# A change to a kernel

A Trainium2 kernel in Tile for eight cores. Each change is traced through the code before it is run; then its result is given, and at the end why.

## The inputs

From the reference program:

~~~python
kernel_name = 'mk_adaln_d1_jaxref_r8_1c12f7'
~~~

The reference program's inputs, by name, type and shape, before any split over the cores:

~~~text
L0_attn_hidden_states: bfloat16 [4, 512, 256]
L0_attn_Wq: bfloat16 [2048, 256]
L0_attn_bq: bfloat16 [2048]
L0_attn_Wk: bfloat16 [2048, 256]
L0_attn_bk: bfloat16 [2048]
L0_attn_Wv: bfloat16 [2048, 256]
L0_attn_bv: bfloat16 [2048]
L0_attn_Wo: bfloat16 [256, 2048]
L0_attn_bo: bfloat16 [256]
L0_ffn_W_fc: bfloat16 [1024, 256]
L0_ffn_W_proj: bfloat16 [256, 1024]
L0_c: bfloat16 [4, 256]
L0_wmod: bfloat16 [256, 1536]
~~~

## The kernel

This version passes the check below.

~~~python
import numpy as np
import ml_dtypes
from concourse import mybir
import concourse.bass as bass
from concourse.libnrt import (
    PhysicalAddress,
    get_dma_mask_from_physical,
    logical_to_physical_core_id,
)
from concourse.masks import make_identity
F = mybir.dt.float32
B = mybir.dt.bfloat16
A = mybir.AluOpType
AF = mybir.ActivationFunctionType
X = mybir.AxisListType.X
POOL = mybir.EngineType.Pool
PSUM = bass.MemoryType.PSUM
SC = 128.0 ** -0.5
CHUNKS = [(0, 1), (2, 3)]
ACT = mybir.EngineType.Activation
DVE = mybir.EngineType.DVE
PE = mybir.EngineType.PE
def input_shard_spec():
    all8 = ("core_a", "core_b", "hbm")
    bat = ("core_a", "core_b")
    return {
        "L0_attn_hidden_states": (bat, None, None),
        "L0_c": (bat, None),
        "L0_attn_Wq": ("hbm", None),
        "L0_attn_Wk": ("hbm", None),
        "L0_attn_Wv": ("hbm", None),
        "L0_attn_bq": ("hbm",),
        "L0_attn_bk": ("hbm",),
        "L0_attn_bv": ("hbm",),
        "L0_attn_Wo": (None, "hbm"),
        "L0_ffn_W_fc": (all8, None),
        "L0_ffn_W_proj": (None, all8),
    }
ORDER = """
TW11:T EXP:S TW00:T XN3:V F5:T XN1:V STB:G ETW11:V MOD:T ETW00:S XN2:V TW01:T XN0:V BIAS:T M1:V ETW01:S TA0:V HT0:T F3:T EH0:S HT1:T BQ:V F3:T EH1:V
TW10:T TB0:V TW20:T ETW10:S PJ01:T ETW20:S TA1:V TC0:G PJ11:T RAW010:S TB1:V RAW011:S TW30:T TC1:V TW21:T RAW110:S RT010:G RT011:V PJ10:T RAW111:S
ETW21:V ETW30:V GT:T RAW101:S RT110:V RAW100:S TT:T RT111:G GA:V TW31:T ETT:S PJ20:T ETW31:V GN:S RT101:V WV1:T RAW200:S GB:V RT100:G WO1:T RAW201:S
RO11:V PJ31:T EWV1:S GC:V RT201:V PJ30:T RAW310:S AG:G RO10:V RAW311:S GBO:G WV0:T RT200:V RAW301:S PJ00:T BB0:G RT311:V RAW300:S EWV0:V BB1:G PJ21:T
RAW001:S RT300:V RT301:G RAW000:S RT310:V WO0:T RAW211:S RT000:V VP1:T RAW210:S EWO0:V RT001:G VP0:T RT211:V EVP1:S RO00:V EVP0:S VP2:T RO20:V W20:V
RO31:G VP3:T RO30:V EVP2:S W21:V EVP3:S S_4:T RO01:V RT210:G F2:T EWO1:V S_0:T M_4:V BE:T X_4:S M_0:V F1:T RO21:V S_10:T X_0:S EBE:V F10:T R_4:V
M_10:V N_4:G S_1:T R_0:V X_10:S N_0:V T_0:T M_1:V S_2:T ET_0:S R_10:V N_10:V X_1:S C_0_0:T M_2:V T_4:T T_10:T EC_0_0:S R_1:V ET_4:V S_9:T X_2:S N_1:V
C_4_0:T M_9:V T_1:T F8:T ET_1:V X_9:S EC_4_0:V S_5:T R_2:V ET_10:V N_2:G C_1_0:T M_5:V S_6:T EC_1_0:S R_9:V C_10_0:T X_5:S M_6:V N_9:G T_2:T EC_10_0:V
X_6:S S_3:T ET_2:V R_5:V C_2_2:T M_3:V N_5:G S_7:T EC_2_2:V X_3:S T_9:T R_6:V M_7:V C_2_0:T N_6:G T_5:T EC_2_0:S S_8:T ET_9:S ET_5:V O01:T R_3:V M_8:V
X_7:S N_3:V O00:T X_8:S X00:V R_7:V N_7:V C_5_0:T ES0:V T_3:T SQ:S EC_5_0:V SW0:G T_7:T R_8:V ET_3:V C_9_0:T N_8:V T_6:T EC_9_0:S ET_7:V C_3_0:T X10:V
T_8:T ET_6:V EC_3_0:S LN0:V C_7_0:T F4:T ET_8:V EC_7_0:S LR0:G C_6_0:T X20:V F3:T EC_6_0:S HP00:T HP01:T C_8_0:T H200:V H201:S UP01:T EC_8_0:S UP00:T
RL01:S O10:T RL00:V HQ01:V HQ00:V O11:T ES1:S SW1:G FO0:T X01:V X11:V GP0:T LN1:V MS0:V LR1:S MR0:G LRI1:V X21:V FIN0:V HP11:T HP10:T H211:S H210:V
SEND0:G UP11:T UP10:T RL11:S F2:T RL10:S HQ11:V UP13:T HQ10:G UP12:T RL13:V F7:T RL12:S HQ13:V HQ12:V GP1:T FO1:T MS1:V MR1:S MRI1:V FIN1:V SEND1:G
"""
def _tables():
    d = np.arange(0, 128, 2, dtype=np.float32)
    inv = (1.0 / (np.float32(10000.0) ** (d / np.float32(128)))).astype(np.float32)
    fr = inv[:, None] * np.arange(512, dtype=np.float32)[None, :]
    cs = np.stack([np.cos(fr), np.sin(fr)], 1)
    cs = np.concatenate([cs, cs], 0).astype(ml_dtypes.bfloat16)
    sel = np.zeros((2, 128, 2), np.float32)
    sel[0, :, 0] = 1.0
    sel[1, :, 1] = 1.0
    return cs, sel
def kernel(tc, ins, outs):
    nc = tc.nc
    V, S, G, T = nc.vector, nc.scalar, nc.gpsimd, nc.tensor
    cs_np, sel_np = _tables()
    cs_d = nc.inline_tensor(cs_np, name="rope_tab")
    sel_d = nc.inline_tensor(sel_np, name="half_sel")
    x_d = ins["L0_attn_hidden_states"]
    Wq, Wk, Wv, Wo = (ins["L0_attn_W" + n] for n in "qkvo")
    bq, bk, bv, bo = (ins["L0_attn_b" + n] for n in "qkvo")
    Wfc, Wpj = ins["L0_ffn_W_fc"], ins["L0_ffn_W_proj"]
    c_d, wm_d = ins["L0_c"], ins["L0_wmod"]
    with (
        tc.tile_pool(name="const", bufs=1) as cp,
        tc.tile_pool(name="work", bufs=2) as wp,
        tc.tile_pool(name="pss", bufs=2, space=PSUM) as pS,
        tc.tile_pool(name="psp", bufs=2, space=PSUM) as pP,
        tc.tile_pool(name="psc", bufs=1, space=PSUM) as pC,
    ):
        x_sb = cp.tile([128, 4, 256], B, name="x_sb")
        x_r = x_d[0].rearrange("(c p) i -> p c i", p=128)
        cT = cp.tile([128, 2], B, name="cT")
        rows = cp.tile([24, 128], B, name="rows")
        wm = cp.tile([128, 2, 1536], B, name="wm")
        wm_r = wm_d[:, :].rearrange("(k p) j -> p k j", p=128)
        wqk = [cp.tile([128, 8, 256], B, name=n) for n in ("wq", "wk")]
        wv = cp.tile([128, 8, 256], B, name="wv")
        wo = cp.tile([128, 2, 1024], B, name="wo")
        wq_r = Wq[:, :].rearrange("(h d) i -> d h i", d=128)
        wk_r = Wk[:, :].rearrange("(h d) i -> d h i", d=128)
        wv_r = Wv[:, :].rearrange("(h d) i -> d h i", d=128)
        cs = cp.tile([128, 2, 512], B, name="cs")
        wfc = cp.tile([128, 256], B, name="wfc")
        wpj = cp.tile([128, 2, 128], B, name="wpj")
        bo_b = cp.tile([128, 256], B, name="bo_b")
        hbT = T.partition_id() % 2
        hbG = G.partition_id() % 2
        jnk = cp.tile([1, 2], F, name="jnk")
        wz = cp.tile([128, 128], B, name="wz")
        V.memset(jnk[:], 1.0)
        V.memset(wz[:], 0.0)
        S.activation(jnk[:, 0:1], jnk[:, 1:2], AF.Exp)
        nc.sync.dma_start(out=x_sb[:, 0:2], in_=x_r[:, 0:2])
        nc.scalar.dma_start(out=cT[:], in_=c_d[0].rearrange("(k p) -> p k", p=128), allow_slow_non_contiguous=True)
        nc.sync.dma_start(out=x_sb[:, 2:4], in_=x_r[:, 2:4])
        nc.scalar.dma_start(out=wqk[1][:, 0:4], in_=wk_r[:, 0:4])
        nc.sync.dma_start(out=wqk[0][:, 0:4], in_=wq_r[:, 0:4])
        nc.sync.dma_start(out=wm[:, :, 0:512], in_=wm_r[:, :, 0:512])
        nc.sync.dma_start(out=wfc[:], in_=Wfc[:, :])
        nc.sync.dma_start(out=wpj[:], in_=Wpj[:, :].rearrange("(k p) h -> p k h", p=128))
        nc.sync.dma_start(out=cs[:], in_=cs_d[:])
        nc.sync.dma_start(out=wqk[0][:, 4:8], in_=wq_r[:, 4:8])
        nc.sync.dma_start(out=wqk[1][:, 4:8], in_=wk_r[:, 4:8])
        nc.sync.dma_start(out=wv[:], in_=wv_r)
        nc.sync.dma_start(out=wm[:, :, 512:1536], in_=wm_r[:, :, 512:1536])
        nc.sync.dma_start(out=bo_b[:], in_=bo[:].rearrange("(o j) -> o j", o=1).to_broadcast([128, 256]))
        nc.sync.dma_start(out=wo[:], in_=Wo[:, :].rearrange("(k p) o -> p k o", p=128))
        every = cp.tile([128, 8, 512], B, name="every")
        recv = cp.tile([128, 2, 256], B, name="recv")
        fin = cp.tile([128, 2, 8, 256], B, name="fin")
        with (
            tc.manual_schedule(engines={PE, ACT, DVE, POOL}),
            tc.collective(replica_groups=[list(range(8))], shared_outs=[every[:], recv[:], fin[:]], sems=5) as cc,
        ):
            s_w, s_x, s_f = cc.sems[0], cc.sems[1:3], cc.sems[3:5]
            D = {}
            def task(name, *a):
                def deco(f):
                    D[name] = lambda e: f(e, *a)
                    return f
                return deco
            def copy(e, out, in_):
                {"V": V.tensor_copy, "S": S.copy, "G": G.tensor_copy}[e](out, in_)
            def affine(e, out, in_, scale, bias):
                if e == "S":
                    S.activation(out, in_, AF.Identity, bias=bias, scale=scale)
                else:
                    V.tensor_scalar(out, in_, scale, bias, A.mult, A.add)
            def tt(e, *a):
                (V if e == "V" else G).tensor_tensor(*a)
            hf = cp.tile([128, 4], F, name="hf")
            idt = cp.tile([128, 128], B, name="idt")
            msk = cp.tile([128, 128], B, name="msk")
            one1 = cp.tile([1, 128], B, name="one1")
            make_identity(nc, idt[:])
            for r0, bb in ((0, bq), (8, bk), (16, bv)):
                nc.gpsimd.dma_start(out=rows[r0 : r0 + 8, :], in_=bb[:].rearrange("(h d) -> h d", d=128))
            G.memset(hf[:], -0.5)
            G.memset(msk[:], 0.0)
            G.affine_select(out=msk[:], in_=msk[:], pattern=[[-1, 128]], compare_op=A.is_ge, fill=-1.0e9, base=0, channel_multiplier=1)
            G.memset(fin[:, :, 1:8].bitcast(F), 0.0)
            V.memset(one1[:], 1.0)
            def warm(n):
                wz_ps = pC.tile([128, 256], F, name="wz_ps", tag="op")
                for _ in range(n):
                    T.matmul(wz_ps[:, 0:128], wz[:], wz[:], start=True, stop=True)
            ce = cp.tile([128, 2], F, name="ce")
            sT = cp.tile([128, 2], B, name="sT")
            sTb = cp.tile([128, 2, 128], B, name="sTb")
            st = cp.tile([128, 4, 6], F, name="st")
            mv = cp.tile([128, 4, 2], F, name="mv")
            rs = cp.tile([128, 4], F, name="rs")
            nb = cp.tile([128, 4], F, name="nb")
            eps = cp.tile([128, 2], F, name="eps")
            V.memset(eps[:, 0:1], 1e-5)
            V.memset(eps[:, 1:2], 1.1920928955078125e-07)
            xn = cp.tile([128, 4, 256], B, name="xn")
            warm(36)
            S.activation(ce[:], cT[:], AF.Exp, scale=-1.0)
            for c in range(4):
                V.bn_stats(st[:, c], x_sb[:, c])
            for c in range(4):
                V.bn_aggr(mv[:, c], st[:, c])
            S.activation(rs[:], mv[:, :, 1], AF.Sqrt, bias=eps[:, 0:1])
            V.tensor_scalar(ce[:], ce[:], 1.0, None, A.add)
            V.reciprocal(ce[:], ce[:])
            V.tensor_tensor(sT[:], ce[:], cT[:], A.mult)
            V.reciprocal(rs[:], rs[:])
            V.scalar_tensor_tensor(nb[:], mv[:, :, 0], -1.0, rs[:], A.mult, A.mult)
            def xnorm(e, c):
                affine(e, xn[:, c], x_sb[:, c], rs[:, c : c + 1], nb[:, c : c + 1])
            for c in range(4):
                task(f"XN{c}", c)(xnorm)
            @task("EXP")
            def _(e):
                S.activation(jnk[:, 0:1], jnk[:, 1:2], AF.Exp)
            @task("SQ")
            def _(e):
                S.activation(jnk[:, 0:1], jnk[:, 1:2], AF.Sqrt)
            wT = cp.tile([128, 4, 2, 2, 2, 2, 64], B, name="wT")
            wvT = cp.tile([128, 2, 1024], B, name="wvT")
            woT = cp.tile([128, 8, 256], B, name="woT")
            t = {}
            def tw(e, p, wi):
                tp = t["tw", p, wi] = pP.tile([128, 2, 2, 2, 64], B, name="tp", tag="ptp")
                for k in range(2):
                    for h in range(2):
                        T.transpose(tp[:, k, h].rearrange("p a b -> p (a b)"), wqk[wi][:, 2 * p + h, 128 * k : 128 * k + 128], idt[:])
            def e_tw(e, p, wi):
                for k in range(2):
                    copy(e, wT[:, p, wi, k].rearrange("p two h d -> p h two d"), t["tw", p, wi][:, k])
            def wvt(e, half):
                tp = t["wv", half] = pP.tile([128, 2, 4, 128], B, name="tp", tag="ptp")
                for k in range(2):
                    for h in range(4):
                        T.transpose(tp[:, k, h], wv[:, 4 * half + h, 128 * k : 128 * k + 128], idt[:])
            def e_wvt(e, half):
                copy(e, wvT[:, :, 512 * half : 512 * half + 512], t["wv", half][:].rearrange("p k h d -> p k (h d)"))
            qk = cp.tile([128, 4, 2, 2, 512], B, name="qk")
            v_sb = cp.tile([128, 4, 1024], B, name="v_sb")
            hT = cp.tile([128, 2, 512], B, name="hT")
            m1 = cp.tile([128, 4], F, name="m1")
            bqk = cp.tile([128, 2, 8], F, name="bqk")
            bqs = cp.tile([128, 2, 8], F, name="bqs")
            bvb = cp.tile([128, 8], B, name="bvb")
            def pj(e, p, two):
                if ("raw", p) not in t:
                    for n in ("raw", "t1", "t2"):
                        t[n, p] = wp.tile([128, 2, 2, 512], B, name=n, tag=n, bufs=4)
                ps = t["pj", p, two] = pS.tile([128, 2, 512], F, name="pj", tag="sp")
                for wi in range(2):
                    for k in range(2):
                        T.matmul(ps[:, wi], wT[:, p, wi, k, two].rearrange("p h d -> p (h d)"), hT[:, k], start=(k == 0), stop=(k == 1))
            def raw(e, p, two, wi):
                out, in_ = t["raw", p][:, two, wi], t["pj", p, two][:, wi]
                if wi == 0:
                    affine(e, out, in_, SC, bqs[:, two, p : p + 1])
                elif e == "S":
                    S.activation(out, in_, AF.Identity, bias=bqk[:, two, 4 + p : 5 + p])
                else:
                    V.tensor_scalar(out, in_, bqk[:, two, 4 + p : 5 + p], None, A.add)
            def rt(e, p, two, n):
                tt(e, t[("t1", "t2")[n], p][:, two], t["raw", p][:, two], cs[:, n : n + 1].to_broadcast([128, 2, 512]), A.mult)
            def ro(e, p, two):
                tt(e, qk[:, p, two], t["t1", p][:, two], t["t2", p][:, 1 - two], A.add if two else A.subtract)
            def vp(e, c):
                ps = t["vp", c] = pS.tile([128, 2, 512], F, name="pv", tag="sp")
                for half in range(2):
                    for k in range(2):
                        T.matmul(ps[:, half], hT[:, k, 128 * c : 128 * c + 128], wvT[:, k, 512 * half : 512 * half + 512], start=(k == 0), stop=(k == 1))
            def e_vp(e, c):
                copy(e, v_sb[:, c], t["vp", c][:].rearrange("p a b -> p (a b)"))
            for p in range(4):
                for wi in range(2):
                    task(f"TW{p}{wi}", p, wi)(tw)
                    task(f"ETW{p}{wi}", p, wi)(e_tw)
                    for two in range(2):
                        task(f"RAW{p}{two}{wi}", p, two, wi)(raw)
                        task(f"RT{p}{two}{wi}", p, two, wi)(rt)
                for two in range(2):
                    task(f"PJ{p}{two}", p, two)(pj)
                    task(f"RO{p}{two}", p, two)(ro)
                task(f"VP{p}", p)(vp)
                task(f"EVP{p}", p)(e_vp)
            for half in range(2):
                task(f"WV{half}", half)(wvt)
                task(f"EWV{half}", half)(e_wvt)
            @task("BIAS")
            def _(e):
                m_ps = t["m"] = pC.tile([128, 256], F, name="m_ps", tag="cx")
                for two in range(2):
                    for hh in range(2):
                        T.matmul(m_ps[64 * hh : 64 * hh + 64, 16 + 8 * two : 24 + 8 * two], rows[:, 64 * two : 64 * two + 64], idt[0:24, hh:16:2], start=True, stop=True)
                T.matmul(m_ps[:, 32:40], rows[:], idt[0:24, 16:24], start=True, stop=True)
            @task("MOD")
            def _(e):
                m_ps = t["mod"] = pC.tile([128, 256], F, name="mod", tag="op")
                for j in range(4):
                    for k in range(2):
                        T.matmul(m_ps[:, j : j + 1], wm[:, k, 128 * j : 128 * j + 128], sT[:, k : k + 1], start=(k == 0), stop=(k == 1))
            def ht(e, k):
                t["h", k] = pP.tile([128, 512], B, name="h_ps", tag="ptp")
                for c in range(4):
                    T.transpose(t["h", k][:, 128 * c : 128 * c + 128], xn[:, c, 128 * k : 128 * k + 128], idt[:])
            @task("M1")
            def _(e):
                V.tensor_copy(m1[:, 0:2], t["mod"][:, 0:2])
                V.tensor_scalar(m1[:, 2:4], t["mod"][:, 2:4], 1.0, None, A.add)
            for k in range(2):
                task(f"HT{k}", k)(ht)
                @task(f"EH{k}", k)
                def _(e, k):
                    affine(e, hT[:, k], t["h", k][:], m1[:, 2 + k : 3 + k], m1[:, k : k + 1])
            @task("BQ")
            def _(e):
                mb = t["m"][:, 16:32].rearrange("p (a b) -> p a b", a=2)
                V.tensor_copy(bqk[:], mb)
                V.tensor_scalar(bqs[:], mb, SC, None, A.mult)
                V.tensor_copy(bvb[:], t["m"][:, 32:40])
            @task("STB")
            def _(e):
                copy(e, sTb[:], sT[:, :, None].to_broadcast([128, 2, 128]))
            tern = cp.tile([128, 2, 256], B, name="tern")
            mine = cp.tile([128, 512], B, name="mine")
            src = (wfc[:], wpj[:].rearrange("p k h -> p (k h)"))
            g4 = lambda a: a.rearrange("p (g e) -> p g e", g=4)
            def tern_a(e, n):
                s4 = wp.tile([128, 4], F, name="s4", tag="s4")
                sb = t["sb", n] = wp.tile([128, 4], B, name="sb4", tag="sb4")
                th = t["th", n] = wp.tile([128, 2, 4], F, name="th", tag="th")
                V.tensor_reduce(s4[:], g4(src[n]), X, A.add, apply_absolute_value=True)
                V.tensor_scalar(sb[:], s4[:], 1.0 / 64.0, 1e-8, A.mult, A.max)
                V.tensor_scalar(th[:, 0], sb[:], 0.501953125, None, A.mult)
                V.tensor_scalar(th[:, 1], sb[:], -0.501953125, None, A.mult)
            def tern_b(e, n):
                pos = t["pos", n] = wp.tile([128, 256], B, name="pos", tag="pos")
                neg = t["neg", n] = wp.tile([128, 256], B, name="neg", tag="neg")
                th = t["th", n]
                V.tensor_tensor(g4(pos[:]), g4(src[n]), th[:, 0, :, None].to_broadcast([128, 4, 64]), A.is_gt)
                V.tensor_tensor(g4(neg[:]), g4(src[n]), th[:, 1, :, None].to_broadcast([128, 4, 64]), A.is_lt)
            def tern_c(e, n):
                pos, neg, sb = t["pos", n], t["neg", n], t["sb", n]
                tt(e, pos[:], pos[:], neg[:], A.subtract)
                tt(e, g4(tern[:, n]), g4(pos[:]), sb[:, :, None].to_broadcast([128, 4, 64]), A.mult)
            for n in range(2):
                task(f"TA{n}", n)(tern_a)
                task(f"TB{n}", n)(tern_b)
                task(f"TC{n}", n)(tern_c)
            @task("TT")
            def _(e):
                t["tt"] = pP.tile([128, 4, 128], B, name="tt_ps", tag="ptp")
                for n in range(2):
                    for k in range(2):
                        T.transpose(t["tt"][:, 2 * n + k], tern[:, n, 128 * k : 128 * k + 128], idt[:])
            @task("ETT")
            def _(e):
                copy(e, mine[:], t["tt"][:].rearrange("p a b -> p (a b)"))
            @task("AG")
            def _(e):
                inc = cc.remote_dma_broadcast_einops(every[:], mine[:], remote_sem=s_w, repeat="R p f -> S p R f")
                cc.wait_inc(s_w, inc, acquire=[every[:]])
            gg = cp.tile([128, 2, 256], B, name="gg")
            m2 = cp.tile([128, 4], F, name="m2")
            gr = cp.tile([128, 512], F, name="gr")
            g2 = cp.tile([128, 512], F, name="g2")
            gm = cp.tile([128, 512], F, name="gm")
            be = cp.tile([1, 256], B, name="be")
            @task("GT")
            def _(e):
                g_ps = t["g"] = pS.tile([128, 2, 512], F, name="g_ps", tag="sp")
                for gi, j0 in ((0, 512), (1, 1280)):
                    for k in range(2):
                        T.matmul(g_ps[:, 0, 256 * gi : 256 * gi + 256], sTb[:, k], wm[:, k, j0 : j0 + 256], start=(k == 0), stop=(k == 1))
                for j in range(4):
                    for k in range(2):
                        T.matmul(g_ps[:, 1, j : j + 1], wm[:, k, 768 + 128 * j : 768 + 128 * j + 128], sT[:, k : k + 1], start=(k == 0), stop=(k == 1))
            @task("GN")
            def _(e):
                S.activation(gr[:], t["g"][:, 0], AF.Copy, scale=-1.0)
            @task("GA")
            def _(e):
                V.tensor_copy(m2[:, 0:2], t["g"][:, 1, 0:2])
                V.tensor_scalar(m2[:, 2:4], t["g"][:, 1, 2:4], 1.0, None, A.add)
                V.tensor_scalar(g2[:], t["g"][:, 0], 0.0, 2.0, A.is_ge, A.mult)
            @task("GB")
            def _(e):
                V.scalar_tensor_tensor(gm[:], t["g"][:, 0], 0.25, gr[:], A.max, A.max)
            @task("GC")
            def _(e):
                V.scalar_tensor_tensor(gg[:].rearrange("p a b -> p (a b)"), g2[:], 1.0, gm[:], A.subtract, A.mult)
            def wot(e, hh):
                tp = t["wo", hh] = pP.tile([128, 4, 256], B, name="tp", tag="ptp")
                for h in range(4):
                    for k in range(2):
                        T.transpose(tp[:, h, 128 * k : 128 * k + 128], wo[:, k, 128 * (4 * hh + h) : 128 * (4 * hh + h) + 128], idt[:])
            def e_wot(e, hh):
                V.tensor_tensor(woT[:, 4 * hh : 4 * hh + 4], t["wo", hh][:], gg[:, 0:1].to_broadcast([128, 4, 256]), A.mult)
            for hh in range(2):
                task(f"WO{hh}", hh)(wot)
                task(f"EWO{hh}", hh)(e_wot)
            @task("BE")
            def _(e):
                t["be"] = pC.tile([128, 256], F, name="be_ps", tag="cx")
                for h in range(8):
                    T.matmul(t["be"][0:1, 0:256], bvb[:, h : h + 1], woT[:, h], start=(h == 0), stop=(h == 7))
            @task("EBE")
            def _(e):
                copy(e, be[:], t["be"][0:1, 0:256])
            bases = [cp.tile([128, 256], F, name=f"base{ci}") for ci in range(2)]
            gbo = cp.tile([128, 256], F, name="gbo")
            w2g = cp.tile([128, 8, 256], B, name="w2g")
            @task("GBO")
            def _(e):
                tt(e, gbo[:], gg[:, 0], bo_b[:], A.mult)
            def base_b(e, ci):
                own = x_sb[:, bass.ds(hbG + CHUNKS[ci][0], 1)].rearrange("p o i -> p (o i)")
                G.tensor_tensor(bases[ci][:], own, gbo[:], A.add)
            for ci in range(2):
                task(f"BB{ci}", ci)(base_b)
            for h in range(2):
                @task(f"W2{h}", h)
                def _(e, h):
                    tt(e, w2g[:, 4 * h : 4 * h + 4], every[:, 4 * h : 4 * h + 4, 256:512], gg[:, 1:2].to_broadcast([128, 4, 256]), A.mult)
            ITEMS = [(1, 0, 2), (1, 2, 2), (0, 0, 4), (2, 0, 1), (2, 1, 1), (2, 2, 1), (2, 3, 1), (3, 0, 1), (3, 1, 1), (3, 2, 1), (3, 3, 1)]
            ct = [cp.tile([128, 2, 8, 128], B, name=f"ct{ci}") for ci in range(2)]
            def scores(e, i, j, p0, np_):
                w, nh, W = 128 * (j + 1), 2 * np_, 512 // np_
                sp = t["sp", i] = pS.tile([128, nh, W], F, name="sp", tag="sp")
                for q in range(np_):
                    p = p0 + q
                    for two in range(2):
                        for hh in range(2):
                            b0 = 64 * hh
                            T.matmul(sp[:, hh * np_ + q, 0:w], qk[b0 : b0 + 64, p, two, 0, 128 * j : 128 * j + 128], qk[b0 : b0 + 64, p, two, 1, 0:w], start=(two == 0), stop=False)
                    for hh in range(2):
                        T.matmul(sp[:, hh * np_ + q, 128 * j : w], idt[:], msk[:], start=False, stop=True)
            def rowmax(e, i, j, p0, np_):
                w, nh = 128 * (j + 1), 2 * np_
                t["nm", i] = wp.tile([128, 8], F, name="nm", tag="nm", bufs=11)
                V.tensor_reduce(t["nm", i][:, 0:nh], t["sp", i][:, :, 0:w], X, A.max, negate=True)
            def expo(e, i, j, p0, np_):
                w, nh, W = 128 * (j + 1), 2 * np_, 512 // np_
                P = t["P", i] = wp.tile([128, nh, W], B, name="P", tag="P", bufs=7)
                l = t["l", i] = wp.tile([128, 8], F, name="l", tag="l", bufs=11)
                for h in range(nh):
                    S.activation(P[:, h, 0:w], t["sp", i][:, h, 0:w], AF.Exp, bias=t["nm", i][:, h : h + 1], accum_out=l[:, h : h + 1])
            def recip(e, i, j, p0, np_):
                V.reciprocal(t["l", i][:, 0 : 2 * np_], t["l", i][:, 0 : 2 * np_])
            def norm(e, i, j, p0, np_):
                w, nh, W = 128 * (j + 1), 2 * np_, 512 // np_
                P, l = t["P", i], t["l", i]
                if e == "V":
                    for h in range(nh):
                        V.tensor_scalar(P[:, h, 0:w], P[:, h, 0:w], l[:, h : h + 1], None, A.mult)
                else:
                    G.tensor_tensor(P[:, :, 0:w], P[:, :, 0:w], l[:, 0:nh, None].to_broadcast([128, nh, w]), A.mult)
            def ptr(e, i, j, p0, np_):
                nh, nb = 2 * np_, j + 1
                tp = t["tp", i] = pP.tile([128, nh, 4 // np_, 128], B, name="ptp", tag="ptp")
                for h in range(nh):
                    for b in range(nb):
                        T.transpose(tp[:, h, b], t["P", i][:, h, 128 * b : 128 * b + 128], idt[:])
            def e_ptr(e, i, j, p0, np_):
                nh, nb = 2 * np_, j + 1
                t["PT", i] = wp.tile([128, nh, 4 // np_, 128], B, name="PT", tag="PT", bufs=5)
                copy(e, t["PT", i][:, :, 0:nb], t["tp", i][:, :, 0:nb])
            def av(e, i, j, p0, np_, q0):
                nq, nb = min(2, np_), j + 1
                cx = t["cx", i, q0] = pC.tile([128, 2 * nq, 128], F, name="cx", tag="cx")
                for q in range(nq):
                    for hh in range(2):
                        h = 2 * (p0 + q0 + q) + hh
                        for b in range(nb):
                            T.matmul(cx[:, 2 * q + hh], v_sb[:, b, 128 * h : 128 * h + 128], t["PT", i][:, hh * np_ + q0 + q, b], start=(b == 0), stop=(b == nb - 1))
            def e_av(e, i, j, p0, np_, q0):
                h0 = 2 * (p0 + q0)
                copy(e, ct[j // 2][:, j % 2, h0 : h0 + 2 * min(2, np_)], t["cx", i, q0][:])
            for i, it in enumerate(ITEMS):
                for n, f in (("S", scores), ("M", rowmax), ("X", expo), ("R", recip), ("N", norm), ("T", ptr), ("ET", e_ptr)):
                    task(f"{n}_{i}", i, *it)(f)
                for q0 in range(0, it[2], 2):
                    task(f"C_{i}_{q0}", i, *it, q0)(av)
                    task(f"EC_{i}_{q0}", i, *it, q0)(e_av)
            def out_proj(e, ci, own):
                op = t["op", ci, own] = pC.tile([128, 256], F, name="op", tag="cx" if own else "op")
                T.matmul(op[:], one1[:], be[:], start=True, stop=False)
                half = hbT if own else 1 - hbT
                for h in range(8):
                    T.matmul(op[:], ct[ci][:, bass.ds(half, 1), h].rearrange("p o d -> p (o d)"), woT[:, h], start=False, stop=(h == 7))
            def e_snd(e, ci):
                t["snd", ci] = wp.tile([128, 256], B, name="snd", tag="snd")
                copy(e, t["snd", ci][:], t["op", ci, 0][:])
            def x0f(e, ci):
                tt(e, bases[ci][:], t["op", ci, 1][:], bases[ci][:], A.add)
            def swap(e, ci):
                for arm in tc.SwitchCoreId([POOL], n=128):
                    pa = arm.pa
                    cc.remote_dma(recv[:, ci], t["snd", ci][:], remote_sem=s_x[ci], pid=pa.pnc ^ 1, routing_id=pa.rid, dma_engine_mask=get_dma_mask_from_physical(pa.phys, pa.phys ^ 1))
                cc.wait_inc(s_x[ci], 16, acquire=[recv[:, ci]])
            FCN = (4, 2)
            def x1f(e, ci):
                x1 = t["x1", ci] = wp.tile([128, 256], F, name="x1", tag="x1")
                tt(e, x1[:], bases[ci][:], recv[:, ci], A.add)
            def lnst(e, ci):
                st2 = wp.tile([128, 6], F, name="st2", tag="st2")
                mv2 = t["mv2", ci] = wp.tile([128, 2], F, name="mv2", tag="mv2")
                ve2 = t["ve2", ci] = wp.tile([128, 2], F, name="ve2", tag="ve2")
                V.bn_stats(st2[:], t["x1", ci][:])
                V.bn_aggr(mv2[:], st2[:])
                if ci == 0:
                    V.tensor_scalar(ve2[:, 0:1], mv2[:, 1:2], 1e-5, None, A.add)
            def rstd(e, ci, n):
                a = t[n, ci]
                if e == "S":
                    if n == "ve2":
                        S.activation(a[:, 1:2], t["mv2", ci][:, 1:2], AF.Sqrt, bias=eps[:, 0:1])
                    else:
                        S.activation(a[:, 1:2], a[:, 0:1], AF.Sqrt)
                else:
                    G.tensor_tensor(a[:, 1:2], a[:, 0:1], hf[:, 0:1], A.pow)
            def rinv(e, ci, n):
                a = t[n, ci]
                V.reciprocal(a[:, 1:2], a[:, 1:2])
            def x2f(e, ci):
                x2 = t["x2", ci] = wp.tile([128, 256], B, name="x2", tag="x2")
                V.tensor_scalar(x2[:], t["x1", ci][:], t["mv2", ci][:, 0:1], t["ve2", ci][:, 1:2], A.subtract, A.mult)
            def hp(e, ci, k):
                t["hp", ci, k] = pP.tile([128, 128], B, name="hp", tag="ptp")
                T.transpose(t["hp", ci, k][:], t["x2", ci][:, 128 * k : 128 * k + 128], idt[:])
                if ("h2", ci) not in t:
                    t["h2", ci] = wp.tile([128, 2, 128], B, name="h2", tag="h2")
            def e_hp(e, ci, k):
                affine(e, t["h2", ci][:, k], t["hp", ci, k][:], m2[:, 2 + k : 3 + k], m2[:, k : k + 1])
            def fc(e, ci, q):
                if ("hq", ci) not in t:
                    t["hq", ci] = wp.tile([128, 8, 128], B, name="hq", tag="hq")
                n = FCN[ci]
                up = t["up", ci, q] = pS.tile([128, n, 128], F, name="up", tag="sp")
                for r in range(n):
                    for k in range(2):
                        T.matmul(up[:, r], every[:, n * q + r, 128 * k : 128 * k + 128], t["h2", ci][:, k], start=(k == 0), stop=(k == 1))
            def relu(e, ci, q):
                rl = t["rl", ci, q] = wp.tile([128, FCN[ci], 128], B, name="rl", tag="rl", bufs=4)
                if e == "S":
                    S.activation(rl[:], t["up", ci, q][:], AF.Relu)
                else:
                    V.tensor_scalar(rl[:], t["up", ci, q][:], 0.0, None, A.max)
            def sqr(e, ci, q):
                rl, n = t["rl", ci, q], FCN[ci]
                tt(e, t["hq", ci][:, n * q : n * q + n], rl[:], rl[:], A.mult)
            def gram(e, ci):
                hq = t["hq", ci]
                t["gp", ci] = pC.tile([128, 128], F, name="gp", tag="cx")
                for r in range(8):
                    T.matmul(t["gp", ci][:], hq[:, r], hq[:, r], start=(r == 0), stop=(r == 7))
            def proj(e, ci):
                t["fo", ci] = pC.tile([128, 256], F, name="fo", tag="op")
                for r in range(8):
                    T.matmul(t["fo", ci][:], t["hq", ci][:, r], w2g[:, r], start=(r == 0), stop=(r == 7))
            def msq(e, ci):
                jk = wp.tile([128, 128], F, name="jk", tag="jk")
                sq = t["sq", ci] = wp.tile([128, 2], F, name="sq", tag="sq")
                V.tensor_tensor_reduce(jk[:], t["gp", ci][:], idt[:], 1.0 / 1024.0, 1.1920928955078125e-07, A.mult, A.add, sq[:, 0:1])
            def final(e, ci):
                V.scalar_tensor_tensor(fin[:, ci, 0], t["fo", ci][:], t["sq", ci][:, 1:2], t["x1", ci][:], A.mult, A.add)
            def send(e, ci):
                for arm in tc.SwitchCoreId([POOL], n=512):
                    pa, r = arm.pa, arm.logical % 8
                    b0 = arm.logical % 128 - r
                    phys = [logical_to_physical_core_id(b0 + q, arm.node_id_4, trn_type="TRN2") for q in range(8)]
                    t0 = PhysicalAddress.from_phys(phys[0])
                    if r:
                        cc.remote_dma(fin[:, ci, r], fin[:, ci, 0], remote_sem=s_f[ci], pid=t0.pnc, routing_id=t0.rid, dma_engine_mask=get_dma_mask_from_physical(pa.phys, t0.phys))
                    else:
                        n = sum(bin(get_dma_mask_from_physical(q, t0.phys)).count("1") for q in phys[1:])
                        cc.wait_inc(s_f[ci], n, acquire=[fin[:, ci]])
                j0 = CHUNKS[ci][0]
                o_r = outs[0].rearrange("b (c p) i -> p b c i", p=128)
                f_r = fin[:, ci].rearrange("p (b h) i -> p b h i", h=2)
                for h, eng in enumerate((nc.sync, nc.scalar if ci else nc.sync)):
                    eng.dma_start(out=o_r[:, :, j0 + h], in_=f_r[:, :, h])
            for ci in range(2):
                for n, f in (("ES", e_snd), ("X0", x0f), ("SW", swap), ("X1", x1f), ("LN", lnst), ("X2", x2f), ("GP", gram), ("FO", proj), ("MS", msq), ("FIN", final), ("SEND", send)):
                    task(f"{n}{ci}", ci)(f)
                for own in range(2):
                    task(f"O{ci}{own}", ci, own)(out_proj)
                for h in range(2):
                    task(f"HP{ci}{h}", ci, h)(hp)
                    task(f"H2{ci}{h}", ci, h)(e_hp)
                for q in range(8 // FCN[ci]):
                    task(f"UP{ci}{q}", ci, q)(fc)
                    task(f"RL{ci}{q}", ci, q)(relu)
                    task(f"HQ{ci}{q}", ci, q)(sqr)
                for n, a in (("LR", "ve2"), ("MR", "sq")):
                    task(f"{n}{ci}", ci, a)(rstd)
                    task(f"{n}I{ci}", ci, a)(rinv)
            for one in ORDER.split():
                name, e = one.split(":")
                if name in D:
                    D[name](e)
                else:
                    warm(int(name[1:]))
~~~

## The check

Each version is built for the chip and then run in the instruction-level simulator with its race detector on. The run must end, and the outputs must be finite and agree with the reference within bounds. A version can fail by a data race, a semaphore race, a deadlock, NaN or inf, wrong values, a read of memory that it has not written, or a refusal by the build. The simulator fills memory that was never written with NaN and refuses most reads of bytes that still belong to an earlier tile. Tile gives a tile its slot at its first write; tiles of one tag take their slots in the order in which the code first writes them, while other ready work may be reordered; a deadlock over slots is found when the kernel is built. The race detector takes semaphore waits and drains, with what follows from them, as order. Queue order serves between TensorE's matmuls and transposes, except in the row-tile case below; on another engine it does not order a compute instruction's write after an earlier compute instruction's read, whatever the distance. It also counts as data races, when nothing orders them, two engines on one PSUM bank and 32-partition quadrant, reads included; two matmuls from different row tiles of one tiling mode into one bank and quadrant; and two Pool instructions in which different Q7 cores both read or both write the same 16 partitions, the cores being counted from each operand's start partition. A wait on an engine's compute instruction covers its earlier compute instructions. Most reads of SBUF or PSUM bytes last written under another tensor's name are refused, padding included.

## Change 1, to the kernel above

~~~diff
--- before.py
+++ after.py
@@ -37,19 +37,20 @@
         "L0_ffn_W_proj": (None, all8),
     }
 ORDER = """
-TW11:T EXP:S TW00:T XN3:V F5:T XN1:V STB:G ETW11:V MOD:T ETW00:S XN2:V TW01:T XN0:V BIAS:T M1:V ETW01:S TA0:V HT0:T F3:T EH0:S HT1:T BQ:V F3:T EH1:V
-TW10:T TB0:V TW20:T ETW10:S PJ01:T ETW20:S TA1:V TC0:G PJ11:T RAW010:S TB1:V RAW011:S TW30:T TC1:V TW21:T RAW110:S RT010:G RT011:V PJ10:T RAW111:S
-ETW21:V ETW30:V GT:T RAW101:S RT110:V RAW100:S TT:T RT111:G GA:V TW31:T ETT:S PJ20:T ETW31:V GN:S RT101:V WV1:T RAW200:S GB:V RT100:G WO1:T RAW201:S
-RO11:V PJ31:T EWV1:S GC:V RT201:V PJ30:T RAW310:S AG:G RO10:V RAW311:S GBO:G WV0:T RT200:V RAW301:S PJ00:T BB0:G RT311:V RAW300:S EWV0:V BB1:G PJ21:T
-RAW001:S RT300:V RT301:G RAW000:S RT310:V WO0:T RAW211:S RT000:V VP1:T RAW210:S EWO0:V RT001:G VP0:T RT211:V EVP1:S RO00:V EVP0:S VP2:T RO20:V W20:V
-RO31:G VP3:T RO30:V EVP2:S W21:V EVP3:S S_4:T RO01:V RT210:G F2:T EWO1:V S_0:T M_4:V BE:T X_4:S M_0:V F1:T RO21:V S_10:T X_0:S EBE:V F10:T R_4:V
-M_10:V N_4:G S_1:T R_0:V X_10:S N_0:V T_0:T M_1:V S_2:T ET_0:S R_10:V N_10:V X_1:S C_0_0:T M_2:V T_4:T T_10:T EC_0_0:S R_1:V ET_4:V S_9:T X_2:S N_1:V
-C_4_0:T M_9:V T_1:T F8:T ET_1:V X_9:S EC_4_0:V S_5:T R_2:V ET_10:V N_2:G C_1_0:T M_5:V S_6:T EC_1_0:S R_9:V C_10_0:T X_5:S M_6:V N_9:G T_2:T EC_10_0:V
-X_6:S S_3:T ET_2:V R_5:V C_2_2:T M_3:V N_5:G S_7:T EC_2_2:V X_3:S T_9:T R_6:V M_7:V C_2_0:T N_6:G T_5:T EC_2_0:S S_8:T ET_9:S ET_5:V O01:T R_3:V M_8:V
-X_7:S N_3:V O00:T X_8:S X00:V R_7:V N_7:V C_5_0:T ES0:V T_3:T SQ:S EC_5_0:V SW0:G T_7:T R_8:V ET_3:V C_9_0:T N_8:V T_6:T EC_9_0:S ET_7:V C_3_0:T X10:V
-T_8:T ET_6:V EC_3_0:S LN0:V C_7_0:T F4:T ET_8:V EC_7_0:S LR0:G C_6_0:T X20:V F3:T EC_6_0:S HP00:T HP01:T C_8_0:T H200:V H201:S UP01:T EC_8_0:S UP00:T
-RL01:S O10:T RL00:V HQ01:V HQ00:V O11:T ES1:S SW1:G FO0:T X01:V X11:V GP0:T LN1:V MS0:V LR1:S MR0:G LRI1:V X21:V FIN0:V HP11:T HP10:T H211:S H210:V
-SEND0:G UP11:T UP10:T RL11:S F2:T RL10:S HQ11:V UP13:T HQ10:G UP12:T RL13:V F7:T RL12:S HQ13:V HQ12:V GP1:T FO1:T MS1:V MR1:S MRI1:V FIN1:V SEND1:G
+TW01:T EXP:S TW10:T XN0:V F5:T XN2:V STB:G ETW10:V MOD:T XN1:S XN3:V TW11:T ETW01:V BIAS:T ETW11:S BQ:V HT1:T M1:V EH1:V HT0:T F2:T EH0:V TW30:T TA0:V
+ETW30:S TW31:T PJ11:T ETW31:S TA1:V PJ31:T RAW111:S TB0:V RAW110:S TW00:T TB1:V TC0:G WV0:T RAW310:S PJ30:T ETW00:V RAW311:S EWV0:V RT111:G RT311:V
+PJ01:T RAW301:S RT310:V RAW300:S WO1:T RAW011:S RT301:V GT:T TC1:G RAW010:S RT300:V WV1:T GN:S RT011:V PJ00:T RO31:G EWV1:S GB:V GA:V RAW001:S TT:T
+F2:T RT010:V RAW000:S VP1:T RO30:G GC:V ETT:S RT001:V VP0:T EVP1:S GBO:V RO01:V TW20:T EVP0:S AG:G PJ10:T RT000:V RT110:G EWO1:V ETW20:S S_10:T
+RAW100:S RO00:V TW21:T RAW101:S M_10:V WO0:T ETW21:S RT100:G S_7:T EWO0:V X_10:S F3:T M_7:V BE:T W21:G W20:V PJ20:T X_7:S EBE:V RO10:V F3:T RAW200:S
+GBE:V PJ21:T R_7:V RT101:G R_10:V RAW201:S N_10:V RT200:V S_3:T RAW210:S T_10:T RAW211:S M_3:V BB0:G VP3:T RT210:V RT201:G X_3:S RT211:V F5:T RO11:V
+EVP3:S VP2:T RO20:V BB1:G RO21:V S_0:T EVP2:S N_7:G ET_10:V R_3:V S_2:T M_0:V N_3:V X_0:S T_7:T M_2:V T_3:T C_10_0:T ET_7:V X_2:S S_1:T R_0:V ET_3:V
+N_0:V C_7_0:T M_1:V T_0:T EC_7_0:S R_2:V S_9:T ET_0:V X_1:S N_2:G C_0_0:T M_9:V EC_10_0:S S_5:T R_1:V EC_0_0:V X_9:S N_1:G T_2:T M_5:V C_3_0:T S_4:T
+ET_2:V EC_3_0:S X_5:S R_9:V T_1:T M_4:V N_9:G C_2_2:T C_2_0:T EC_2_2:S ET_1:V S_8:T EC_2_0:S R_5:V C_1_0:T N_5:V X_4:S M_8:V T_9:T T_5:T EC_1_0:S
+S_6:T ET_9:V X_8:S O01:T R_4:V M_6:V N_4:G ET_5:V O00:T X_6:S X00:V R_8:V N_8:V T_4:T SQ:S ES0:V C_9_0:T R_6:V ET_4:V SW0:G T_8:T N_6:V C_5_0:T
+EC_9_0:S ET_8:V T_6:T EC_5_0:S C_4_0:T X10:V ET_6:V C_8_0:T EC_4_0:S LN0:V C_6_0:T EC_8_0:S EC_6_0:S LR0:G O10:T X20:V HP00:T HP01:T O11:T H200:V
+H201:S ES1:V SW1:G UP00:T X01:V UP01:T RL00:S X11:V F6:T RL01:S HQ00:V LN1:V GP00:T FO00:T HQ01:V LR1:S GP01:T LRI1:V X21:V FO01:T MS0:V HP10:T HP11:T
+MR0:G H210:S H211:V UP10:T FIN00:V UP11:T RL10:S F2:T SEND00:G RL11:S HQ10:V UP12:T HQ11:V UP13:T RL12:S GP10:T GP11:T RL13:S FO10:T HQ12:V FO11:T
+HQ13:V GP12:T GP13:T FO12:T MS1:V FO13:T MR1:S MRI1:V FIN10:V FIN11:V SEND10:G SEND11:G
 """
 def _tables():
     d = np.arange(0, 128, 2, dtype=np.float32)
@@ -77,7 +78,7 @@
         tc.tile_pool(name="work", bufs=2) as wp,
         tc.tile_pool(name="pss", bufs=2, space=PSUM) as pS,
         tc.tile_pool(name="psp", bufs=2, space=PSUM) as pP,
-        tc.tile_pool(name="psc", bufs=1, space=PSUM) as pC,
+        tc.tile_pool(name="psc", bufs=2, space=PSUM) as pC,
     ):
         x_sb = cp.tile([128, 4, 256], B, name="x_sb")
         x_r = x_d[0].rearrange("(c p) i -> p c i", p=128)
@@ -108,11 +109,11 @@
         nc.scalar.dma_start(out=wqk[1][:, 0:4], in_=wk_r[:, 0:4])
         nc.sync.dma_start(out=wqk[0][:, 0:4], in_=wq_r[:, 0:4])
         nc.sync.dma_start(out=wm[:, :, 0:512], in_=wm_r[:, :, 0:512])
+        nc.sync.dma_start(out=wqk[1][:, 4:8], in_=wk_r[:, 4:8])
+        nc.sync.dma_start(out=wqk[0][:, 4:8], in_=wq_r[:, 4:8])
+        nc.sync.dma_start(out=cs[:], in_=cs_d[:])
         nc.sync.dma_start(out=wfc[:], in_=Wfc[:, :])
         nc.sync.dma_start(out=wpj[:], in_=Wpj[:, :].rearrange("(k p) h -> p k h", p=128))
-        nc.sync.dma_start(out=cs[:], in_=cs_d[:])
-        nc.sync.dma_start(out=wqk[0][:, 4:8], in_=wq_r[:, 4:8])
-        nc.sync.dma_start(out=wqk[1][:, 4:8], in_=wk_r[:, 4:8])
         nc.sync.dma_start(out=wv[:], in_=wv_r)
         nc.sync.dma_start(out=wm[:, :, 512:1536], in_=wm_r[:, :, 512:1536])
         nc.sync.dma_start(out=bo_b[:], in_=bo[:].rearrange("(o j) -> o j", o=1).to_broadcast([128, 256]))
@@ -122,9 +123,9 @@
         fin = cp.tile([128, 2, 8, 256], B, name="fin")
         with (
             tc.manual_schedule(engines={PE, ACT, DVE, POOL}),
-            tc.collective(replica_groups=[list(range(8))], shared_outs=[every[:], recv[:], fin[:]], sems=5) as cc,
+            tc.collective(replica_groups=[list(range(8))], shared_outs=[every[:], recv[:], fin[:]], sems=6) as cc,
         ):
-            s_w, s_x, s_f = cc.sems[0], cc.sems[1:3], cc.sems[3:5]
+            s_w, s_x, s_f = cc.sems[0], cc.sems[1:3], cc.sems[3:6]
             D = {}
             def task(name, *a):
                 def deco(f):
@@ -143,7 +144,6 @@
             hf = cp.tile([128, 4], F, name="hf")
             idt = cp.tile([128, 128], B, name="idt")
             msk = cp.tile([128, 128], B, name="msk")
-            one1 = cp.tile([1, 128], B, name="one1")
             make_identity(nc, idt[:])
             for r0, bb in ((0, bq), (8, bk), (16, bv)):
                 nc.gpsimd.dma_start(out=rows[r0 : r0 + 8, :], in_=bb[:].rearrange("(h d) -> h d", d=128))
@@ -151,9 +151,8 @@
             G.memset(msk[:], 0.0)
             G.affine_select(out=msk[:], in_=msk[:], pattern=[[-1, 128]], compare_op=A.is_ge, fill=-1.0e9, base=0, channel_multiplier=1)
             G.memset(fin[:, :, 1:8].bitcast(F), 0.0)
-            V.memset(one1[:], 1.0)
             def warm(n):
-                wz_ps = pC.tile([128, 256], F, name="wz_ps", tag="op")
+                wz_ps = pC.tile([128, 256], F, name="wz_ps", tag="cx")
                 for _ in range(n):
                     T.matmul(wz_ps[:, 0:128], wz[:], wz[:], start=True, stop=True)
             ce = cp.tile([128, 2], F, name="ce")
@@ -266,7 +265,7 @@
                 T.matmul(m_ps[:, 32:40], rows[:], idt[0:24, 16:24], start=True, stop=True)
             @task("MOD")
             def _(e):
-                m_ps = t["mod"] = pC.tile([128, 256], F, name="mod", tag="op")
+                m_ps = t["mod"] = pC.tile([128, 256], F, name="mod", tag="cx")
                 for j in range(4):
                     for k in range(2):
                         T.matmul(m_ps[:, j : j + 1], wm[:, k, 128 * j : 128 * j + 128], sT[:, k : k + 1], start=(k == 0), stop=(k == 1))
@@ -336,7 +335,7 @@
             gr = cp.tile([128, 512], F, name="gr")
             g2 = cp.tile([128, 512], F, name="g2")
             gm = cp.tile([128, 512], F, name="gm")
-            be = cp.tile([1, 256], B, name="be")
+            be = cp.tile([128, 256], F, name="be")
             @task("GT")
             def _(e):
                 g_ps = t["g"] = pS.tile([128, 2, 512], F, name="g_ps", tag="sp")
@@ -374,16 +373,19 @@
             def _(e):
                 t["be"] = pC.tile([128, 256], F, name="be_ps", tag="cx")
                 for h in range(8):
-                    T.matmul(t["be"][0:1, 0:256], bvb[:, h : h + 1], woT[:, h], start=(h == 0), stop=(h == 7))
+                    T.matmul(t["be"][:], bvb[:, h : h + 1].to_broadcast([128, 128]), woT[:, h], start=(h == 0), stop=(h == 7))
             @task("EBE")
             def _(e):
-                copy(e, be[:], t["be"][0:1, 0:256])
+                copy(e, be[:], t["be"][:])
             bases = [cp.tile([128, 256], F, name=f"base{ci}") for ci in range(2)]
             gbo = cp.tile([128, 256], F, name="gbo")
             w2g = cp.tile([128, 8, 256], B, name="w2g")
             @task("GBO")
             def _(e):
                 tt(e, gbo[:], gg[:, 0], bo_b[:], A.mult)
+            @task("GBE")
+            def _(e):
+                tt(e, gbo[:], gbo[:], be[:], A.add)
             def base_b(e, ci):
                 own = x_sb[:, bass.ds(hbG + CHUNKS[ci][0], 1)].rearrange("p o i -> p (o i)")
                 G.tensor_tensor(bases[ci][:], own, gbo[:], A.add)
@@ -454,14 +456,13 @@
                     task(f"C_{i}_{q0}", i, *it, q0)(av)
                     task(f"EC_{i}_{q0}", i, *it, q0)(e_av)
             def out_proj(e, ci, own):
-                op = t["op", ci, own] = pC.tile([128, 256], F, name="op", tag="cx" if own else "op")
-                T.matmul(op[:], one1[:], be[:], start=True, stop=False)
+                op = t["op", ci, own] = pC.tile([128, 256], F, name="op", tag="cx")
                 half = hbT if own else 1 - hbT
                 for h in range(8):
-                    T.matmul(op[:], ct[ci][:, bass.ds(half, 1), h].rearrange("p o d -> p (o d)"), woT[:, h], start=False, stop=(h == 7))
+                    T.matmul(op[:], ct[ci][:, bass.ds(half, 1), h].rearrange("p o d -> p (o d)"), woT[:, h], start=(h == 0), stop=(h == 7))
             def e_snd(e, ci):
                 t["snd", ci] = wp.tile([128, 256], B, name="snd", tag="snd")
-                copy(e, t["snd", ci][:], t["op", ci, 0][:])
+                tt(e, t["snd", ci][:], t["op", ci, 0][:], be[:], A.add)
             def x0f(e, ci):
                 tt(e, bases[ci][:], t["op", ci, 1][:], bases[ci][:], A.add)
             def swap(e, ci):
@@ -470,6 +471,7 @@
                     cc.remote_dma(recv[:, ci], t["snd", ci][:], remote_sem=s_x[ci], pid=pa.pnc ^ 1, routing_id=pa.rid, dma_engine_mask=get_dma_mask_from_physical(pa.phys, pa.phys ^ 1))
                 cc.wait_inc(s_x[ci], 16, acquire=[recv[:, ci]])
             FCN = (4, 2)
+            PARTS = ((slice(0, 128),), (slice(0, 64), slice(64, 128)))
             def x1f(e, ci):
                 x1 = t["x1", ci] = wp.tile([128, 256], F, name="x1", tag="x1")
                 tt(e, x1[:], bases[ci][:], recv[:, ci], A.add)
@@ -520,40 +522,48 @@
             def sqr(e, ci, q):
                 rl, n = t["rl", ci, q], FCN[ci]
                 tt(e, t["hq", ci][:, n * q : n * q + n], rl[:], rl[:], A.mult)
-            def gram(e, ci):
-                hq = t["hq", ci]
-                t["gp", ci] = pC.tile([128, 128], F, name="gp", tag="cx")
-                for r in range(8):
+            def gram(e, ci, q):
+                n, hq = FCN[ci], t["hq", ci]
+                if ("gp", ci) not in t:
+                    t["gp", ci] = pC.tile([128, 128], F, name="gp", tag="cx")
+                for r in range(n * q, n * q + n):
                     T.matmul(t["gp", ci][:], hq[:, r], hq[:, r], start=(r == 0), stop=(r == 7))
-            def proj(e, ci):
-                t["fo", ci] = pC.tile([128, 256], F, name="fo", tag="op")
-                for r in range(8):
+            def proj(e, ci, q):
+                n = FCN[ci]
+                if ("fo", ci) not in t:
+                    t["fo", ci] = pC.tile([128, 256], F, name="fo", tag="cx")
+                for r in range(n * q, n * q + n):
                     T.matmul(t["fo", ci][:], t["hq", ci][:, r], w2g[:, r], start=(r == 0), stop=(r == 7))
             def msq(e, ci):
                 jk = wp.tile([128, 128], F, name="jk", tag="jk")
                 sq = t["sq", ci] = wp.tile([128, 2], F, name="sq", tag="sq")
                 V.tensor_tensor_reduce(jk[:], t["gp", ci][:], idt[:], 1.0 / 1024.0, 1.1920928955078125e-07, A.mult, A.add, sq[:, 0:1])
-            def final(e, ci):
-                V.scalar_tensor_tensor(fin[:, ci, 0], t["fo", ci][:], t["sq", ci][:, 1:2], t["x1", ci][:], A.mult, A.add)
-            def send(e, ci):
+            def final(e, ci, u):
+                pr = PARTS[ci][u]
+                V.scalar_tensor_tensor(fin[pr, ci, 0], t["fo", ci][pr], t["sq", ci][pr, 1:2], t["x1", ci][pr], A.mult, A.add)
+            def send(e, ci, u):
+                pr, sem = PARTS[ci][u], s_f[ci + u]
                 for arm in tc.SwitchCoreId([POOL], n=512):
                     pa, r = arm.pa, arm.logical % 8
                     b0 = arm.logical % 128 - r
                     phys = [logical_to_physical_core_id(b0 + q, arm.node_id_4, trn_type="TRN2") for q in range(8)]
                     t0 = PhysicalAddress.from_phys(phys[0])
                     if r:
-                        cc.remote_dma(fin[:, ci, r], fin[:, ci, 0], remote_sem=s_f[ci], pid=t0.pnc, routing_id=t0.rid, dma_engine_mask=get_dma_mask_from_physical(pa.phys, t0.phys))
+                        cc.remote_dma(fin[pr, ci, r], fin[pr, ci, 0], remote_sem=sem, pid=t0.pnc, routing_id=t0.rid, dma_engine_mask=get_dma_mask_from_physical(pa.phys, t0.phys))
                     else:
                         n = sum(bin(get_dma_mask_from_physical(q, t0.phys)).count("1") for q in phys[1:])
-                        cc.wait_inc(s_f[ci], n, acquire=[fin[:, ci]])
+                        cc.wait_inc(sem, n, acquire=[fin[pr, ci]])
                 j0 = CHUNKS[ci][0]
                 o_r = outs[0].rearrange("b (c p) i -> p b c i", p=128)
                 f_r = fin[:, ci].rearrange("p (b h) i -> p b h i", h=2)
                 for h, eng in enumerate((nc.sync, nc.scalar if ci else nc.sync)):
-                    eng.dma_start(out=o_r[:, :, j0 + h], in_=f_r[:, :, h])
+                    eng.dma_start(out=o_r[pr, :, j0 + h], in_=f_r[pr, :, h])
             for ci in range(2):
-                for n, f in (("ES", e_snd), ("X0", x0f), ("SW", swap), ("X1", x1f), ("LN", lnst), ("X2", x2f), ("GP", gram), ("FO", proj), ("MS", msq), ("FIN", final), ("SEND", send)):
+                for n, f in (("ES", e_snd), ("X0", x0f), ("SW", swap), ("X1", x1f), ("LN", lnst), ("X2", x2f), ("MS", msq)):
                     task(f"{n}{ci}", ci)(f)
+                for u in range(len(PARTS[ci])):
+                    task(f"FIN{ci}{u}", ci, u)(final)
+                    task(f"SEND{ci}{u}", ci, u)(send)
                 for own in range(2):
                     task(f"O{ci}{own}", ci, own)(out_proj)
                 for h in range(2):
@@ -563,6 +573,8 @@
                     task(f"UP{ci}{q}", ci, q)(fc)
                     task(f"RL{ci}{q}", ci, q)(relu)
                     task(f"HQ{ci}{q}", ci, q)(sqr)
+                    task(f"GP{ci}{q}", ci, q)(gram)
+                    task(f"FO{ci}{q}", ci, q)(proj)
                 for n, a in (("LR", "ve2"), ("MR", "sq")):
                     task(f"{n}{ci}", ci, a)(rstd)
                     task(f"{n}I{ci}", ci, a)(rinv)
~~~

### Trace

1. Hunks in order.
 - `ORDER`: new queue orders. New names are GBE, GP/FO per q and FIN/SEND per part. Engine moves include XN1 to S, EBE, BB, ES1 and HQ10, with TC1 now on G.
 - Pool `psc`: `bufs=1` becomes 2. The tag "op" disappears, so warm, MOD, O and FO all use "cx".
 - DMA issue order on sync: wk, wq and cs before wfc and wpj.
 - `sems=6`, `s_f = cc.sems[3:6]`.
 - `one1` removed; `be` becomes [128, 256] fp32.
 - BE: stationary operand is a broadcast bias column, output 128 rows. EBE copies it all. GBE adds `be` into `gbo`.
 - out_proj: the bias matmul is dropped and `start=(h == 0)`. e_snd becomes an add of `be`.
 - `PARTS`; gram/proj per q; final/send per u on partition halves for ci 1; registrations.

2. PSUM space. pss holds [128, 2, 512] fp32, 2 banks x 2 = 4. psp holds at most 2 KiB x 2 = 2 banks. psc was one "op" plus one "cx" bank and is now two "cx" banks. The total is 8 in both versions.

3. SBUF space, in bytes per partition.
 - Tiles before the collective block: 46144 (wm 6144, wq and wk 8192, every 8192, fin 8192 among them).
 - hf to xn: 3392. wT, wvT, woT: 16384. qk to bvb: 26816. tern to be: 10272. bases, gbo, w2g: 7168. ct: 8192. This gives 118368.
 - work pool: raw/t1/t2 49152, P 14336, PT 10240, nm and l 704, ternary tiles 2240, tail tiles 14592 = 91264.
 - Sum 209632 against about 208 KiB. The change is +512 for `be` and -256 for `one1`. It fits, with about 3,200 left.

4. Bias algebra. Formerly `op` began with one1 x be in both the own and the sent half. Now the own half gets it through `tt(e, gbo[:], gbo[:], be[:], A.add)` and then base_b; the sent half gets it in e_snd. Is GBE ahead of both readers? The order has EBE:V, RO10, GBE:V, then BB0:G and BB1:G, and GBO:V comes earlier. ES0:V comes far later. Each half receives `be` exactly once. The value is now fp32 instead of bf16.

5. BE operand. `bvb[:, h : h + 1].to_broadcast([128, 128])` is a bf16 stationary with column step 0, K = 128, M = 128, N = 256. The Trainium skill's TensorE page gives a column-step range for fast weight load that contains 0. Each output row is the sum over d and h of bvb times woT, so every partition holds the same row. `start` falls at h = 0 and `stop` at h = 7. EWO1 and EWO0 precede BE, and BQ wrote bvb.

6. Operand legality. GBE, ES0, ES1, X00 and X01 all carry V, so no Pool instruction meets PSUM. e_snd has one PSUM input (`op`) and one SBUF input (`be`), both from partition 0. Remaining uses of `one1`: none; the deleted matmul was the only one.

7. Projection chain, data order.
 - TW01, TW10 and TW11 fill two ptp slots. TW11 needs ETW10:V, which depends on no later PE work. HT1 then needs ETW01 or ETW11.
 - PJ11 follows ETW10 and ETW11; PJ31 follows ETW30 and ETW31; PJ01 follows ETW00 and ETW01; PJ20 follows ETW20 and ETW21.
 - RO31 needs RT310 and RT301; RO30 needs RT300 and RT311; RO01 needs RT010 and RT001; RO00 needs RT000 and RT011; RO10 needs RT100 and RT111; RO11 needs RT110 and RT101; RO20 needs RT200 and RT211; RO21 needs RT210 and RT201. All come earlier.
 - All 16 RAW and 16 RT names occur.

8. ptp in the middle. WO1 holds a slot until EWO1:V, which needs GC. Meanwhile WV1, TT and TW20 go through the other slot: EWV1:S precedes ETT:S, which precedes ETW20:S. Could TT wait on EWO1? No: EWV1 frees the other slot, and the old order already ran WV0 and WO0 through one slot while WO1 was held. TT needs TC0 and TC1 on G, which wait on no later PE work.

9. sp slots. PJ11, PJ31, PJ30, PJ01, GT, PJ00, VP1, VP0, PJ10, S_10, S_7, PJ20, PJ21, S_3, VP3, VP2, S_0, S_2, S_1 and so on. S_7 takes PJ10's slot after RAW100 and RAW101, which precede X_10 on S. PJ20 takes S_10's after X_10. VP3 takes PJ21's after RAW211. S_1 takes S_0's after X_0. S_6 takes S_4's after X_4. Each releaser sits on S or V before anything needing the waiting matmul.

10. Attention. S_0 needs p 0 and 1, with RO11 earlier; S_2 needs all p, with RO21 earlier. X and T share one order (10, 7, 3, 0, 2, 1, 9, 5, 4, 8, 6), so with P `bufs=7` the eighth, X_5, needs only T_10. PT `bufs=5`: ET_1, the sixth, comes after C_10, C_7, C_0 and C_3.

11. cx slots, the merged tag. First trips: warm(36), F5, MOD, BIAS; MOD and BIAS are both live until M1 and BQ, and the next taker, F2, is after both.
 - Middle: C_10_0 and C_7_0 are live; C_0_0 takes C_7_0's slot, since EC_7_0:S precedes EC_10_0:S. C_2_2 and C_2_0 need EC_0_0 and EC_3_0, both ready.
 - O01 and O00 need EC_2_2 or EC_2_0 and EC_1_0; C_9_0 then needs X00, and C_5_0 needs ES0.
 - O10 and O11 need EC_8_0 and EC_6_0; F6 needs ES1; GP00 needs X01; FO00 uses F6's slot.

12. Split gram and proj. Is a warm tile asked for while gp and fo are both open? Between GP00 and FO01 there is none. F2 comes after FO01 and takes gp0's slot after MS0; FIN00 frees fo0. From GP10 to FO13 there is none. Two groups are open together, but the PSUM page's clearing by `first_mm` covers only its own bank, and gp and fo hold different banks. r runs 0-3, 4-7 for ci 0 and 0-1 ... 6-7 for ci 1, so `r == 0` and `r == 7` each occur once. HQ precedes its GP and FO: HQ12 before GP12, HQ13 before GP13. MS1 reads gp after GP13, while FO13 writes another bank.

13. Cross-engine waits between cores. X10:V waits for the peer's SW0:G, which needs ES0:V, earlier on V. X11 needs SW1, which needs ES1:V, earlier. W20:V waits for AG:G, which needs ETT. No core waits for something the peer issues after its own wait. After SEND00:G only SEND10 and SEND11 remain on G.

14. Split send. s_f[ci + u] gives index 0 for ci 0 and 1, 2 for ci 1: three distinct semaphores, `cc.sems[3:6]`, each with one wait. FIN10 and FIN11 take partitions 0:64 and 64:128, and all operands (fo, sq, x1, fin) start at the same partition. `acquire=[fin[pr, ci]]` covers every byte that `f_r[pr, :, h]` reads. Does `n` still hold for 64 partitions? It sums mask bits per sender, not partitions. The body of remote_dma is left out; 64 divides by 16, so each masked engine can still have a share.

15. Memset of `fin[:, :, 1:8]` on G against remote writes. TC0 and TC1 on G follow the memset, TT waits for them, then ETT, then AG; a sender's FIN needs w2g, hence that AG. The chain stands.

16. Weighing. No fault was found. The riskiest new access is the half-partition remote write with its count, closed by three separate semaphores and by `n` depending on masks only. Next is the merged cx tag, closed by F2 standing after FO01 and by X01 before GP00. The forecast is a pass.

Verdict before the run: it passes the check (chance of passing: 85 in 100).

### Result

The version passed the check.

## Why change 1 passed

A near version deadlocked:

~~~text
concourse.bass_interp.DeadlockException: Deadlock detected!
Tile m_ps_296 (needed by I-297, InstMatmult from kernel.py::264) is waiting for a slot of tag 'cx' of pool 'psc' (bufs=1); all of that tag's slots are held by mod_278.
If the tiles on a line above must be live at the same time, raise bufs= for their tag or give some of them another tag.
Core 0, ins I-298, InstMatmult from kernel.py::264 deadlocked waiting for instruction I-297, InstMatmult from kernel.py::264 to start in instruction I-298
Core 0, ins I-299, InstMatmult from kernel.py::264 deadlocked waiting for instruction I-297, InstMatmult from kernel.py::264 to start in instruction I-299
[cut]
~~~

From that version to this one:

~~~diff
--- before.py
+++ after.py
@@ -79,5 +79,5 @@
         tc.tile_pool(name="pss", bufs=2, space=PSUM) as pS,
         tc.tile_pool(name="psp", bufs=2, space=PSUM) as pP,
-        tc.tile_pool(name="psc", bufs=1, space=PSUM) as pC,
+        tc.tile_pool(name="psc", bufs=2, space=PSUM) as pC,
     ):
         x_sb = cp.tile([128, 4, 256], B, name="x_sb")
~~~

The merge of tag "op" into "cx" is where the near version broke. In the new `ORDER`, MOD:T comes before BIAS:T, and M1:V, which reads `t["mod"]` and so frees its slot, stands after BQ:V, which reads `t["m"]`. Both tiles are therefore live at once under one tag. With `bufs=1`, the first matmul of BIAS waits for the slot that `mod` holds; `mod` is released only by M1. BQ needs BIAS, and on the vector queue, kept in written order under `tc.manual_schedule`, M1 stands behind BQ. That closes the cycle. The message names it: `m_ps_296` waits for tag 'cx' of 'psc' (bufs=1), "held by mod_278".

`tc.tile_pool(name="psc", bufs=2, space=PSUM) as pC` gives `m_ps` the second slot. Later pairs need it too: gp and fo of one chunk are open together.

Two banks for psc, four for pss and two for psp make the eight that the Trainium skill's PSUM page gives, so the second buffer fits. In the kernel before the change `mod` had tag "op" and `m_ps` tag "cx", and M1 preceded BQ, so the pair never shared a slot.

On a chip. No chip run of this version is shown, and a pass in the simulator leaves that open.

The trace in hindsight. The forecast was right. Step 11 decided it: "MOD and BIAS are both live until M1 and BQ", with two slots for them; step 2 closes the bank count. Step 12 keeps the later pairs apart from the warm tiles.

Step 1 is false in naming BB among the engine moves: BB0 and BB1 carry G in both orders. The verdict does not rest on it.

Step 3's sums hold with each tile rounded up to 32 bytes per partition.

Step 14 rested on the left-out body of remote_dma; the pass settles its doubt about 64 partitions in the simulator.

To carry over. When two PSUM tags are merged, list the tiles live together in the new queue order and check that `bufs` covers them, especially where the reader that frees one stands behind a reader of the other on the same engine.
